# A change to a kernel

A Trainium2 kernel in raw Bass. Each change is traced through the code before it is run; then its result is given, and at the end why.

## The inputs

From the reference program:

~~~python
kernel_name = 'mk_adaln_d4_jaxref_r8_5d3a4a'
~~~

The reference program's inputs, by name, type and shape:

~~~text
L0_attn_x: float32 [1, 1024, 256]
L0_attn_Wq: float32 [1024, 256]
L0_attn_Wkv: float32 [2048, 256]
L0_attn_q_scale: float32 [128]
L0_attn_k_scale: float32 [128]
L0_attn_Wg: float32 [8, 256]
L0_attn_bg: float32 [8]
L0_attn_Wo: float32 [256, 1024]
L0_ffn_W_q: float32 [256, 128]
L0_ffn_keys: float32 [2, 64, 64]
L0_ffn_down_embed: float32 [512, 256]
L0_ffn_up_embed: float32 [512, 256]
L0_ffn_gate_w: float32 [256, 1024]
L0_ffn_up_w: float32 [256, 1024]
L0_ffn_down_w: float32 [1024, 256]
L0_c: float32 [1, 256]
L0_wmod: float32 [256, 1536]
L1_attn_Wq: float32 [256, 256]
L1_attn_bq: float32 [256]
L1_attn_Wk: float32 [256, 256]
L1_attn_bk: float32 [256]
L1_attn_Wv: float32 [256, 256]
L1_attn_bv: float32 [256]
L1_attn_Wbeta: float32 [256, 2]
L1_attn_bbeta: float32 [2]
L1_attn_Walpha: float32 [256, 2]
L1_attn_balpha: float32 [2]
L1_ffn_gate_weight: float32 [64, 256]
L1_ffn_gate_up_proj: float32 [64, 192, 256]
L1_ffn_down_proj: float32 [64, 256, 96]
L1_ffn_similarity: float32 [64, 64]
L1_c: float32 [1, 256]
L1_wmod: float32 [256, 1536]
L2_attn_Wq: float32 [256, 256]
L2_attn_Wk: float32 [256, 256]
L2_attn_Wv: float32 [256, 256]
L2_attn_Wo: float32 [256, 256]
L2_attn_conv_w: float32 [256, 1, 4]
L2_attn_conv_b: float32 [256]
L2_attn_Wig: float32 [256, 256]
L2_attn_big: float32 [256]
L2_attn_Wog: float32 [256, 256]
L2_attn_bog: float32 [256]
L2_attn_Wg: float32 [256, 16]
L2_attn_bg: float32 [16]
L2_attn_vnw: float32 [16]
L2_attn_vnb: float32 [16]
L2_attn_mnw: float32 [16]
L2_attn_mnb: float32 [16]
L2_attn_gnw: float32 [256]
L2_attn_gnb: float32 [256]
L2_attn_ln1w: float32 [256]
L2_attn_ln1b: float32 [256]
L2_attn_ln2w: float32 [256]
L2_attn_ln2b: float32 [256]
L2_attn_Wgate: float32 [256, 1024]
L2_attn_Wval: float32 [256, 1024]
L2_attn_Wout: float32 [1024, 256]
L2_ffn_gate_weight: float32 [8, 256]
L2_ffn_gate_w: float32 [8, 176, 256]
L2_ffn_up_w: float32 [8, 176, 256]
L2_ffn_down_w: float32 [8, 256, 176]
L2_ffn_sh_gate_w: float32 [352, 256]
L2_ffn_sh_up_w: float32 [352, 256]
L2_ffn_sh_down_w: float32 [256, 352]
L2_c: float32 [1, 256]
L2_wmod: float32 [256, 1536]
L3_attn_Wq: float32 [256, 2048]
L3_attn_Wk: float32 [256, 2048]
L3_attn_Wv: float32 [256, 2048]
L3_attn_Wo: float32 [2048, 256]
L3_attn_betas: float32 [1, 16, 1, 128]
L3_ffn_gate_w: float32 [8, 256]
L3_ffn_W: float32 [256, 256]
L3_ffn_atoms: float32 [64, 2048]
L3_ffn_expert_atom_weights: float32 [8, 64]
L3_ffn_importance: float32 [8, 2048]
L3_ffn_mask_idx: int32 [2048]
L3_c: float32 [1, 256]
L3_wmod: float32 [256, 1536]
~~~

## The kernel

This version passes the check below. Parts that the changes do not touch are left out, as marked.

~~~python
from contextlib import ExitStack, contextmanager
import numpy as np
import concourse.bass as bass
import concourse.mybir as mybir
F32 = mybir.dt.float32
F32R = mybir.dt.float32r
I32 = mybir.dt.int32
ACT = mybir.ActivationFunctionType
ALU = mybir.AluOpType
AX = mybir.AxisListType
P = 128
T = 1024
D = 256
DB = D // P
CH = 512
NCH = T // CH
TT = T // P
# ... lines 18 to 22 left out
        self.sem, self.done, self.turn, self.each, self.k = sem, 0, None, 0, 0
# ... lines 24 to 32 left out
        self.turn, self.each, self.k = turn, each, 0
    def leave(self, turns):
        assert self.k == self.each, (self.k, self.each)
        self.done, self.turn, self.k = self.done + turns * self.each, None, 0
class Core:
# ... lines 38 to 47 left out
        self.bank = ctx.enter_context(nc.psum_tensor("bank", [P, 8, CH], F32))
# ... lines 49 to 52 left out
    def sem(self, name):
        if self.local is None:
            return self.ctx.enter_context(self.nc.semaphore(name))
# ... lines 56 to 73 left out
def chunk(c):
    return slice(c * CH, (c + 1) * CH)
# ... lines 76 to 94 left out
class Modulations:
    def __init__(self, k, ctx):
        self.k = k
        self.cs = ctx.enter_context(k.nc.sbuf_tensor("cs", [P, 4 * DB], F32))
# ... lines 99 to 110 left out
    def on_scalar(self, act, layers):
        for n in layers:
            act.wait_ge(self.w_in[n], 16)
            for b in range(DB):
                act.activation(self.w[n][:, b], self.w[n][:, b], ACT.Identity,
                               scale=self.cs[:, n * DB + b:n * DB + b + 1]).then_inc(self.scaled, 1)
# ... lines 117 to 129 left out
        k, step, first, count = self.k, self.k.dve_chain, layers[0], len(layers)
# ... lines 131 to 135 left out
        for at in (SCALE_A, SCALE_B):
            s = mod[:, :, at:at + DB]
            step.link(dve, dve.tensor_scalar(s, s, 1.0, None, ALU.add))
        for at in (GATE_A, GATE_B):
# ... lines 140 to 174 left out
        self.k, self.src, self.dst, self.scale, self.shift = k, src, dst, scale, shift
        self.at = self.PIECES * k.calls.setdefault("layernorms", 0)
# ... lines 177 to 258 left out
        for half in range(2):
            self.load(sp, half, half)
def gated_units(k, name, weights, units, gate, src=None, rows=None, turn=1, rows_per_turn=0, owner=None,
# ... lines 262 to 274 left out
    with ExitStack() as ctx:
        def sb(n, shape, dt=F32):
            return ctx.enter_context(nc.sbuf_tensor(f"{name}_{n}", shape, dt))
# ... lines 278 to 424 left out
def owners(f, count=2):
    def pieces(j):
        out, at = [], j * P
        while at < (j + 1) * P:
            end = min((at // f + 1) * f, (j + 1) * P)
# ... lines 430 to 436 left out
def l0_attention(k, norm):
# ... lines 438 to 441 left out
    v_w_in, v_ready, v_copied, g_ready, gate_exp, gate_one, gates_ready, mask_ready, qscale_in = (
        k.sem("l0_" + n) for n in ("v_w_in", "v_ready", "v_copied", "g_ready", "gate_exp", "gate_one", "gates_ready",
                                   "mask_ready", "qscale_in"))
    qk_ready, sq_ready, ss_ready, ss_clamped, rn_ready, qk_normed, scores_ready, scores_read, best_ready, probs_exp, probs_ready = (
# ... lines 446 to 449 left out
    pt_ready, pt_copied, pt_odd_copied, o_ready, o_copied, vh_ready, y_ready, y_done = (
        k.sem("l0_" + n) for n in ("pt_ready", "pt_copied", "pt_odd_copied", "o_ready", "o_copied", "vh_ready", "y_ready", "y_done"))
    with ExitStack() as ctx:
        def sb(n, shape, dt=F32):
            return ctx.enter_context(nc.sbuf_tensor("l0_" + n, shape, dt))
# ... lines 455 to 472 left out
        pt = sb("pt", [P, TT, 2, P])
        o = sb("o", [P, H, T])
        def turned(n):
            return k.bank[:, 2 + n, :].rearrange("p (t a q) -> p t a q", t=2, a=2)
        with nc.Block() as block:
# ... lines 478 to 490 left out
            def _(pool):
# ... lines 492 to 502 left out
                def values(h):
                    pool.wait_ge(o_copied, h * 2 + 2)
                    pool.tensor_copy(vh[:], v[:, :, bass.ds(h * P, P)]).then_inc(vh_ready, 1)
# ... lines 506 to 517 left out
            def _(pe):
# ... lines 519 to 527 left out
                for t in range(TT):
                    if t % (TT // NCH) == 0:
                        pe.wait_ge(h_split, t // (TT // NCH) + 1)
                    for n in range(2):
# ... lines 532 to 539 left out
                        last.then_inc(v_ready, 1)
# ... lines 541 to 556 left out
                def turn_probs(h, part):
                    pe.wait_ge(probs_ready, h * 2 + (part + 1))
                    if part:
                        pe.wait_ge(pt_copied, h * 2 + 1)
                        pe.wait_ge(pt_odd_copied, h * 2 + 1)
                    for t in range(4 * part, 4 * part + 4):
                        for side in range(2):
                            at = (t % 2) * 256 + side * P
                            last = pe.transpose(k.bank[:, 2 + t // 2 % 2, at:at + P], sc[:, t, tile(side)],
                                                k.ident[:])
                        if t % 2:
                            last.then_inc(pt_ready, 1)
                def mix_values(h, part):
                    pe.wait_ge(pt_copied, h * 2 + (part + 1))
# ... lines 571 to 577 left out
                def head(h, final):
# ... lines 579 to 587 left out
                    if not final:
                        project(h + 1)
                        pe.wait_ge(scores_read, h + 1)
# ... lines 591 to 614 left out
            def _(act):
                act.wait_ge(v_w_in, 48)
                act.activation(wv_hi[:], wv[:], ACT.Identity).then_inc(wv_hi_ready, 1)
# ... lines 618 to 620 left out
                def high_parts(h):
                    act.wait_ge(w_in, h * 16 + 16)
                    act.activation(wqk_hi[:], wqk[:], ACT.Identity).then_inc(w_hi_ready, 1)
                norm.wait(act)
                for c in range(NCH):
                    act.activation(h_hi[:, :, chunk(c)], k.h[:, :, chunk(c)], ACT.Identity).then_inc(h_hi_ready, 1)
                high_parts(0)
                for j in range(2 * TT):
                    act.wait_ge(v_ready, j + 1)
# ... lines 630 to 632 left out
                act.activation(gates[:], gates[:], ACT.Exp, scale=-1.0).then_inc(gate_exp, 1)
# ... lines 634 to 637 left out
                def factors(h, n):
# ... lines 639 to 641 left out
                    act.activation(both, both, ACT.Exp, scale=-0.5).then_inc(rn_ready, 1)
                def head(h, final):
# ... lines 644 to 653 left out
                    for n in range(2):
# ... lines 655 to 657 left out
                        act.activation(pt[:, 4 * n:4 * n + 2], turned(0), ACT.Identity).then_inc(pt_copied, 1)
# ... lines 659 to 672 left out
            def _(dve):
# ... lines 674 to 702 left out
                def head(h, final):
# ... lines 704 to 709 left out
                    dve.sem_inc(scores_read, 1)
# ... lines 711 to 717 left out
                    for part in range(2):
# ... lines 719 to 722 left out
                        dve.tensor_tensor(s[:, four], s[:, four], over(st[:, 2, four], KW, 2), ALU.mult
                                          ).then_inc(probs_ready, 1)
                        if not final:
                            clamp(h + 1, 2 + part)
                    for n in range(2):
                        dve.wait_ge(pt_ready, h * 4 + (2 * n + 2))
                        dve.tensor_copy(pt[:, 4 * n + 2:4 * n + 4], turned(1)).then_inc(pt_odd_copied, 1)
# ... lines 730 to 747 left out
def l0_ffn(k, norm, mods):
    nc, d = k.nc, k.dram
    TOP, KEYS, E, EB = 8, 64, 512, 4
# ... lines 751 to 758 left out
    with ExitStack() as outer:
# ... lines 760 to 762 left out
        with ExitStack() as ctx:
            def sb(n, shape):
                return ctx.enter_context(nc.sbuf_tensor("l0f_" + n, shape, F32))
            wq = sb("wq", [P, DB, P])
            keys = sb("keys", [KEYS, 2, KEYS])
# ... lines 768 to 780 left out
            with nc.Block() as block:
# ... lines 782 to 785 left out
                def _(sp):
                    sp.dma_start(wq[:], d["l0f_wq"].rearrange("(b p) n -> p b n", p=P)).then_inc(w_in, 16)
                    sp.dma_start(keys[:], d["l0f_keys"].rearrange("g p n -> p g n")).then_inc(w_in, 16)
# ... lines 789 to 916 left out
def l1_attention(k, norm):
# ... lines 918 to 925 left out
    with ExitStack() as ctx:
        def sb(n, shape):
            return ctx.enter_context(nc.sbuf_tensor("l1_" + n, shape, F32))
# ... lines 929 to 949 left out
        at = sb("at", [P, TT, H, P])
# ... lines 951 to 957 left out
        with nc.Block() as block:
# ... lines 959 to 985 left out
            def _(pe):
# ... lines 987 to 1037 left out
                for t in range(TT - 1):
# ... lines 1039 to 1041 left out
                    if t % 2 or t == TT - 2:
                        last.then_inc(s["delta_ready"], 1)
# ... lines 1044 to 1056 left out
            def _(act):
# ... lines 1058 to 1060 left out
                act.activation(zt[:, 0], zt[:, 0], ACT.Exp, scale=-1.0).then_inc(s["z_exp"], 1)
# ... lines 1062 to 1073 left out
                act.activation(rn[:], rn[:], ACT.Exp, scale=-0.5).then_inc(s["k_rn_ready"], 1)
# ... lines 1075 to 1087 left out
            def _(dve):
# ... lines 1089 to 1126 left out
                keys = qkv[:, :, 1]
                dve.tensor_tensor(keys, keys, over(rn[:], P, 3), ALU.mult).then_inc(s["k_normed"], 1)
# ... lines 1129 to 1133 left out
                dve.tensor_tensor(kw[:], keys, over(te[:], P, 3), ALU.mult).then_inc(s["kw_ready"], 1)
                for t in range(TT - 1):
                    if t % 2 == 0:
                        dve.wait_ge(s["delta_ready"], t // 2 + 1)
# ... lines 1138 to 1156 left out
def l1_ffn(k, norm):
# ... lines 1158 to 1162 left out
    rows = nc.dram_tensor("l1f_token_weights", (E, T), F32, kind="Internal").ap()
    with ExitStack() as outer:
        weights = UnitWeights(k, outer, "l1m", d["l1f_win"], d["l1f_wout"])
        with ExitStack() as ctx:
            def sb(n, shape, dt=F32):
                return ctx.enter_context(nc.sbuf_tensor("l1f_" + n, shape, dt))
# ... lines 1169 to 1183 left out
            with nc.Block() as block:
                @block.sync
                def _(sp):
# ... lines 1187 to 1190 left out
                    sp.dma_start(rows, eff[:]).then_inc(s["stored"], 16)
# ... lines 1192 to 1231 left out
                def _(act):
# ... lines 1233 to 1236 left out
                    for a in range(2):
                        act.wait_ge(s["wt_ready"], a + 1)
                        act.activation(wt[:, a, :], k.bank[0:E, 2 + 2 * a:4 + 2 * a, :].rearrange("p n q -> p (n q)"),
                                       ACT.Identity).then_inc(s["wt_copied"], 1)
                    for c in range(NCH):
                        act.wait_ge(s["eff_ready"], c + 1)
                        act.activation(eff[:, chunk(c)], k.bank[0:E, 6 + c, :], ACT.Identity).then_inc(s["eff_copied"], 1)
# ... lines 1244 to 1287 left out
class HeadNorm:
    TILES = [(b, c) for b in range(DB) for c in range(NCH)]
    def __init__(self, k, ctx, name, buf, group, eps, var_bank, mean_bank=None, like=None):
        self.k, self.buf, self.group, self.eps = k, buf, group, eps
        self.var_bank, self.mean_bank = var_bank, mean_bank
        self.sq, self.rs = (like.sq, like.rs) if like else (
            ctx.enter_context(k.nc.sbuf_tensor(f"{name}_{n}", [P, DB, T], F32)) for n in ("square", "root"))
# ... lines 1295 to 1314 left out
    def root(self, act, n):
# ... lines 1316 to 1319 left out
        act.activation(r, r, ACT.Exp, scale=-0.5).then_inc(self.root_ready, 1)
def l2_attention(k, norm):
    nc, d = k.nc, k.dram
    HD, TAPS, PROJ = 16, 4, 6
    Q, K, V, IG, G, OG = range(PROJ)
# ... lines 1325 to 1328 left out
    with ExitStack() as outer:
# ... lines 1330 to 1336 left out
        with ExitStack() as ctx:
            def sb(n, shape):
                return ctx.enter_context(nc.sbuf_tensor("l2_" + n, shape, F32))
# ... lines 1340 to 1375 left out
            with ExitStack() as inner:
                norm1 = LayerNorm(k, inner, k.h, hp[:, :, TAPS - 1:], col("ln1w"), col("ln1b"))
                with nc.Block() as block:
# ... lines 1379 to 1381 left out
                    def _(act):
                        act.wait_ge(s["w_in"], 16)
                        act.activation(w_hi[:], w[:], ACT.Identity).then_inc(s["w_hi_ready"], 1)
# ... lines 1385 to 1390 left out
            with nc.Block() as block:
# ... lines 1392 to 1433 left out
                def _(act):
                    for c in range(NCH):
                        act.activation(h_hi[:, :, chunk(c)], hp[:, :, TAPS - 1 + c * CH:TAPS - 1 + (c + 1) * CH],
                                       ACT.Identity).then_inc(s["h_hi_ready"], 1)
# ... lines 1438 to 1455 left out
            keys = HeadNorm(k, ctx, "l2_keys", pr[:, K], hsum, 1, 4)
            values = HeadNorm(k, ctx, "l2_values", pr[:, V], hmean, 0, 0, 0)
# ... lines 1458 to 1460 left out
            with nc.Block() as block:
                @block.tensor
                def _(pe):
# ... lines 1464 to 1469 left out
                    for n in tiles:
                        pe.wait_ge(keys.root_ready, n + 1)
                        queries.var(pe, n)
                    for n in tiles:
                        pe.wait_ge(s["scanned"], n // NCH + 1)
# ... lines 1475 to 1511 left out
                def _(dve):
# ... lines 1513 to 1525 left out
                    for n in tiles:
                        dve.wait_ge(keys.root_ready, n + 1)
# ... lines 1528 to 1560 left out
def l2_ffn(k, norm):
    nc, d = k.nc, k.dram
    E, GROUPS, F, UNITS = 8, 4, 176, 14
    names = ("w_in", "logits_ready", "shifted", "probs_exp", "weights_ready", "wt_ready", "wt_copied", "stored")
    s = {n: k.sem("l2f_" + n) for n in names}
    rows = nc.dram_tensor("l2f_token_weights", (E + 1, T), F32, kind="Internal").ap()
    with ExitStack() as outer:
        weights = UnitWeights(k, outer, "l2e", d["l2f_win"], d["l2f_wout"])
        with ExitStack() as ctx:
            def sb(n, shape):
                return ctx.enter_context(nc.sbuf_tensor("l2f_" + n, shape, F32))
# ... lines 1572 to 1578 left out
            with nc.Block() as block:
                @block.sync
                def _(sp):
# ... lines 1582 to 1584 left out
                    sp.dma_start(rows, wt[:]).then_inc(s["stored"], 16)
# ... lines 1586 to 1602 left out
                def _(act):
# ... lines 1604 to 1608 left out
                    act.activation(wt[:], k.bank[0:E + 1, 1:3, :].rearrange("p n q -> p (n q)"), ACT.Identity
# ... lines 1610 to 1639 left out
        gated_units(k, "l2e", weights, UNITS, gate_col(k, 2, GATE_B), rows=rows, turn=UNITS,
                    owner=lambda j: routed(j) if j * P < E * F else shared)
def l3_attention(k, norm):
    nc, d = k.nc, k.dram
    H, HP, S = 16, 2, 64
    PAIRS, NS = H // HP, T // S
    R = S // H
    W1 = P + 1
    CHAIN = HP * (NS - 1)
    INV_SCALE = float(P) ** -0.5
    EVEN, ODD = slice(0, S), slice(S, P)
# ... lines 1651 to 1657 stand in the diff
             "probs_ready", "pt_ready", "pt_copied", "dot_ready", "dot_scaled", "mem_ready", "mem_copied",
             "read_ready", "inv_ready", "delta_ready", "turned", "reads_added", "y_ready", "x_added", "h_hi_ready",
             "h_split", "w_hi_ready", "w_split", "probs_zeroed")
    s = {n: k.sem("l3_" + n) for n in names}
    with ExitStack() as ctx:
        def sb(n, shape, dt=F32):
            return ctx.enter_context(nc.sbuf_tensor("l3_" + n, shape, dt))
        beta = sb("beta", [P, H])
        bt = sb("bt", [P, 2, HP])
        mask_all = sb("mask_all", [P, P])
        mask = sb("mask", [P, S])
        turn = sb("turn", [P, P])
# ... lines 1670 to 1674 left out
        nkt = sb("nkt", [P, HP, TT, 2, P])
        qk = sb("qk", [P, HP, 2, T])
        sg = sb("sg", [P, HP, TT, 4, S])
        keys = sb("keys", [P, HP, T])
# ... lines 1679 to 1681 left out
        dr = sb("dr", [P, HP, NS, P + 2])
        inv = sb("inv", [P, HP, 2])
        sc = sb("sc", [P, HP, TT, S])
        st = sb("st", [P, HP, 2, TT])
# ... lines 1686 to 1691 stand in the diff
        with nc.Block() as block:
            @block.sync
            def _(sp):
                sp.dma_start(beta[:], d["l3_betas"]).then_inc(s["betas_in"], 16)
# ... lines 1696 to 1700 left out
                with sp.Fori(1, PAIRS) as i:
# ... lines 1702 to 1704 left out
            def _(pool):
# ... lines 1706 to 1709 left out
                for half in HALF:
                    step.link(pool, pool.tensor_copy(mask[half], mask_all[half, half]))
                step.link(pool, pool.tensor_copy(turn[:].rearrange("p (o j r) -> p o j r", o=2, r=R),
# ... lines 1713 to 1715 left out
                step.link(pool, pool.memset(dr[:, :, :, P:P + 2], -1.0))
                pool.sem_inc(s["const_ready"], 1)
                for a in range(HP):
                    for half in (v[ODD, :, a, 0, :], v[EVEN, :, a, 1, :], nkt[ODD, a, :, 0, :],
                                 nkt[EVEN, a, :, 1, :]):
                        step.link(pool, pool.memset(half, 0.0))
                pool.sem_inc(s["zeroed"], 1)
                norm.wait(pool)
                pool.memset(norm.sq[:], 0.0).then_inc(s["probs_zeroed"], 1)
            @block.tensor
# ... lines 1726 to 1743 stand in the diff
                                    pe.wait_ge(s["scores_read"], i * HP + 1)
                            for q, (b, hq, wq) in enumerate(parts):
# ... lines 1746 to 1763 stand in the diff
                        pe.wait_ge(s["v_odd_copied"], i * 2 + (a + 1))
                        for t in range(TT):
                            last = pe.transpose(k.bank[:, V_BANKS[a] + t // 4, (t % 4) * P:(t % 4 + 1) * P],
                                                keys[:, a, tile(t)], k.ident[:])
                        last.then_inc(s["kt_ready"], 1)
                    def scores(a):
                        pe.wait_ge(s["qk_copied"], i * 8 + (4 + 4 * a))
                        if a:
                            pe.wait_ge(s["kt_even_copied"], i * HP + 1)
                            pe.wait_ge(s["kt_odd_copied"], i * HP + 1)
                        for t in range(TT):
                            for o, half in enumerate(HALF):
                                at = slice(t * P + o * S, t * P + (o + 1) * S)
                                last = pe.matmul(k.bank[half, SCORES[a], t * S:(t + 1) * S], qk[:, a, 1, at],
# ... lines 1778 to 1782 left out
                    def write_memory(n, a):
                        if n:
                            pe.wait_ge(s["delta_ready"], i * CHAIN + (HP * (n - 1) + a + 1))
                        else:
                            pe.wait_ge(s["kt_even_copied"], i * HP + (a + 1))
                            pe.wait_ge(s["kt_odd_copied"], i * HP + (a + 1))
                            pe.wait_ge(s["first_ready"], i + 1)
# ... lines 1790 to 1842 stand in the diff
                        first_divisor(a)
                    for a in range(HP):
                        write_memory(0, a)
# ... lines 1846 to 1869 stand in the diff
                pe.wait_ge(s["probs_zeroed"], 1)
                pair(0, True)
# ... lines 1872 to 1879 stand in the diff
                act.preload_act_table(ACT.Sigmoid)
                act.wait_ge(s["betas_in"], 16)
                act.activation(beta[:], beta[:], ACT.Sigmoid).then_inc(s["betas_ready"], 1)
                act.preload_act_table_set(EXP_LN)
                act.wait_ge(s["zeroed"], 1)
                norm.wait(act)
                act.activation(h_hi[:], k.h[:], ACT.Identity).then_inc(s["h_hi_ready"], 1)
                def high_part(i, b):
                    act.wait_ge(s["w_in"], i * 16 + 16)
                    act.activation(w_hi[:, b], w[:, b], ACT.Identity).then_inc(s["w_hi_ready"], 1)
                def pair(i, final):
                    def queries_keys(j):
                        a, n = j // 4, j % 4
                        act.wait_ge(s["qk_ready"], i * 8 + (j + 1))
                        if j >= 2:
                            act.wait_ge(s["sigma_ready"], i * 8 + (j - 1))
                        act.activation(e[:, n % 2, :], k.bank[:, 4 + n, :], ACT.Exp).then_inc(s["exp_ready"], 1)
                        act.activation(qk[:, a, n // 2, chunk(n % 2)], k.bank[:, 4 + n, :], ACT.Identity
                                       ).then_inc(s["qk_copied"], 1)
                    def values_copy(c):
                        at = V_BANKS[c]
                        act.wait_ge(s["v_ready"], i * 2 + (c + 1))
                        act.activation(v[EVEN, 4 * c:4 * c + 4, :, 0, :], k.bank[EVEN, at:at + 2, :].rearrange(
                            "p n (t a q) -> p (n t) a q", t=2, a=HP), ACT.Identity).then_inc(s["v_even_copied"], 1)
                    def keys_copy(a):
                        at = V_BANKS[a]
# ... lines 1906 to 1918 stand in the diff
                        act.activation(mem[:, a, (n + 1) % 2, 0:W1], k.bank[:, MEM + a, 0:W1], ACT.Identity
                                       ).then_inc(s["mem_copied"], 1)
                    def exponential(a):
                        act.wait_ge(s["shifted"], i * HP + (a + 1))
                        act.activation(sc[:, a], sc[:, a], ACT.Exp).then_inc(s["probs_exp"], 1)
                    def probs_copy(a, c):
# ... lines 1925 to 1961 stand in the diff
                    pair(i, False)
                pair(PAIRS - 1, True)
            @block.vector
            def _(dve):
# ... lines 1966 to 1972 left out
                def low_part(i, b):
                    dve.wait_ge(s["w_hi_ready"], i * DB + (b + 1))
                    dve.tensor_tensor(w_lo[:, b], w[:, b], w_hi[:, b].bitcast(F32), ALU.subtract
                                      ).then_inc(s["w_split"], 1)
                def add_projection(turn):
                    dve.wait_ge(s["y_ready"], turn)
                    for m in range(DB):
                        for a in range(HP):
                            xs = k.x[:, m, :].rearrange("p (g q) -> p g q", q=S)[:, :, bass.ds(
                                turn * (R * HP) + (R * a - R * HP), R)]
                            last = dve.scalar_tensor_tensor(
                                xs, k.bank[:, Y, m * P + a * S:m * P + (a + 1) * S].rearrange(
# ... lines 1985 to 1990 stand in the diff
                        dve.wait_ge(s["exp_ready"], i * 8 + (j + 1))
                        dve.tensor_scalar(e[:, n % 2, :], e[:, n % 2, :], 1.0, None, ALU.min).then_inc(s["capped"], 1)
                        dve.wait_ge(s["capped"], i * 8 + (j + 1))
                        dve.wait_ge(s["qk_copied"], i * 8 + (j + 1))
                        if n < 2:
                            dst, part = keys[:, a, chunk(n)], lambda ap: ap
                        else:
                            dst, part = sg[:, a, 4 * (n - 2):4 * (n - 1), 1:3, :], by_segment
                        dve.scalar_tensor_tensor(dst, part(qk[:, a, n // 2, chunk(n % 2)]), 1.0, part(e[:, n % 2, :]),
                                                 ALU.add, ALU.max).then_inc(s["sigma_ready"], 1)
                    def values_copy(c):
                        at = V_BANKS[c]
                        dve.wait_ge(s["v_ready"], i * 2 + (c + 1))
                        dve.tensor_copy(v[ODD, 4 * c:4 * c + 4, :, 1, :], k.bank[ODD, at:at + 2, :].rearrange(
                            "p n (t a q) -> p (n t) a q", t=2, a=HP)).then_inc(s["v_odd_copied"], 1)
                    def keys_copy(a):
                        at = V_BANKS[a]
                        dve.wait_ge(s["kt_ready"], i * HP + (a + 1))
                        dve.tensor_scalar(nkt[ODD, a, :, 1, :], k.bank[ODD, at:at + 2, :].rearrange(
                            "p n (t q) -> p (n t) q", q=P), -1.0, None, ALU.mult).then_inc(s["kt_odd_copied"], 1)
                    def read_scores(a):
                        dve.wait_ge(s["scores_ready"], i * HP + (a + 1))
                        dve.scalar_tensor_tensor(sc[:, a], k.bank[:, SCORES[a], :].rearrange("p (t q) -> p t q", q=S),
                                                 INV_SCALE, over(mask[:], TT), ALU.mult, ALU.add
                                                 ).then_inc(s["scores_read"], 1)
                    def largest(a):
                        dve.wait_ge(s["scores_read"], i * HP + (a + 1))
                        step.link(dve, dve.tensor_reduce(st[:, a, 0, :], sc[:, a], AX.X, ALU.max))
                    def shift(a):
                        dve.tensor_tensor(sc[:, a], sc[:, a], over(st[:, a, 0, :], S, 2), ALU.subtract
                                          ).then_inc(s["shifted"], 1)
                    def total(a):
                        dve.wait_ge(s["probs_exp"], i * HP + (a + 1))
                        step.link(dve, dve.tensor_reduce(st[:, a, 0, :], sc[:, a], AX.X, ALU.add))
                        step.link(dve, dve.reciprocal(st[:, a, 1, :], st[:, a, 0, :]))
                    def normalize(a, o):
                        half = HALF[o]
                        return dve.tensor_tensor(probs[half, a, :, half], sc[half, a], over(st[half, a, 1, :], S, 2),
                                                 ALU.mult)
                    def delta(n, a):
                        at = i * CHAIN + (HP * (n - 1) + a + 1)
                        dve.wait_ge(s["read_ready"], at)
                        dve.reciprocal(inv[:, a, n % 2:n % 2 + 1], k.bank[:, READ + a, P:P + 1]
                                       ).then_inc(s["inv_ready"], 1)
                        dve.wait_ge(s["inv_ready"], at)
# ... lines 2036 to 2087 stand in the diff
                with dve.Fori(1, PAIRS - 1) as i:
                    step.enter(i - 1, 8)
# ... lines 2090 to 2095 stand in the diff
    E, A, N = 8, 64, 2048
    COPIES, K3 = (0, 32, 64), 96
    LOW_VAL, LOW_RT = slice(64, 96), slice(32, 64)
    UNITS = N // P
    PAIRS = UNITS // 2
    names = ("w_in", "idx_in", "ea_in", "iota_ready", "logits_ready", "shifted", "probs_exp", "weights_ready",
             "rt_ready", "rt_copied", "ea_shifted", "ea_exp", "ea_ready", "eat_ready", "eat_copied", "imp_ready",
             "delta_ready", "values_ready", "pick_made", "put_made", "up_ready", "copied", "gated", "hi_ready",
# ... lines 2104 to 2106 left out
    with ExitStack() as ctx:
        def sb(n, shape, dt=F32):
            return ctx.enter_context(nc.sbuf_tensor("l3f_" + n, shape, dt))
# ... lines 2110 to 2132 left out
        g = sb("g", [P, NCH, CH])
        a = sb("a", [P, NCH, CH])
        a_hi, a_lo = (sb("a_" + n, [P, NCH, CH], F32R) for n in ("hi", "lo"))
        h_hi, h_lo = (sb("h_" + n, [P, DB, T], F32R) for n in ("hi", "lo"))
        with nc.Block() as block:
# ... lines 2138 to 2158 left out
            def _(pe):
# ... lines 2160 to 2167 left out
                def dense(n):
                    mm, c = n // NCH, n % NCH
# ... lines 2170 to 2172 left out
                def deltas(n):
                    if n >= 2:
                        pe.wait_ge(s["values_ready"], n - 1)
                    pe.matmul(k.bank[0:K3, n % 2, :], eat[:], atoms[:, chunk(n)], start=True, stop=True
                              ).then_inc(s["delta_ready"], 1)
# ... lines 2178 to 2195 left out
                pe.wait_ge(s["h_split"], NCH)
# ... lines 2197 to 2230 left out
            def _(act):
# ... lines 2232 to 2252 left out
                for n in range(N // CH):
                    act.wait_ge(s["values_ready"], n + 1)
                    act.activation(val_all[:, chunk(n)], imp[:, chunk(n)], ACT.Identity).then_inc(s["val_hi_ready"], 1)
                def high(i, n, first=False):
# ... lines 2257 to 2259 left out
                    act.activation(a_hi[:, n % 2, :], a[:, n % 2, :], ACT.Identity).then_inc(s["hi_ready"], 1)
# ... lines 2261 to 2272 left out
            def _(dve):
# ... lines 2274 to 2308 left out
                for n in range(N // CH):
                    dve.wait_ge(s["delta_ready"], n + 1)
# ... lines 2311 to 2358 left out
                dve.wait_ge(s["summed"], 4 * PAIRS)
# ... lines 2360 to 2385 left out
        for n, (layer, part, half) in enumerate(steps):
# ... lines 2387 to 2479 left out
~~~

## The check

Each version is built for the chip and then run in the instruction-level simulator with its race detector on. The run must end, and the outputs must be finite and agree with the reference within bounds. A version can fail by a data race, a semaphore race, a deadlock, NaN or inf, wrong values, a read of memory that it has not written, or a refusal by the build. The simulator fills memory that was never written with NaN and refuses most reads of bytes that still belong to an earlier tile.

## Change 1, to the kernel above

~~~diff
--- before.py
+++ after.py
@@ -1651,7 +1651,8 @@
     HALF = (EVEN, ODD)
     MEM, READ, Y, SCORES = 4, 6, 3, (5, 0)
     V_BANKS = (0, 2)
-    Y_AT = (0, 5, 10, 15, 20, 24, 28, 32)
+    Y_PARTS = 32
+    LAST = TT - 1
     names = ("betas_in", "betas_ready", "wo_in", "w_in", "const_ready", "zeroed", "v_ready", "v_even_copied",
              "v_odd_copied", "qk_ready", "qk_copied", "exp_ready", "capped", "sigma_ready", "keys_placed", "kt_ready",
              "kt_even_copied", "kt_odd_copied", "first_ready", "scores_ready", "scores_read", "shifted", "probs_exp",
@@ -1686,6 +1687,7 @@
         probs = norm.sq[:].rearrange("p a (t q) -> p a t q", q=P)
         pt = qk[:, :, 0, :].rearrange("p a (t q) -> p a t q", q=P)
         att = k.h
+        att_by_half = k.h[:].rearrange("p a (t o q) -> p a o t q", o=2, q=S)
         att_by_row = k.h[:].rearrange("p a (g j r) -> p (a g) j r", j=H, r=R)
         def by_segment(ap):
             return ap.rearrange("p (t o q) -> p t o q", o=2, q=S)
@@ -1726,18 +1728,31 @@
             def _(pe):
                 norm.on_tensor(pe)
                 norm.wait(pe)
-                def project_out(turn, part):
-                    if part == 0:
-                        pe.wait_ge(s["reads_added"], turn * 4)
-                    for mj in range(Y_AT[part], Y_AT[part + 1]):
+                def project_out(turn, begin, end):
+                    if begin == 0:
+                        pe.wait_ge(s["reads_added"], turn * 8)
+                    for mj in range(begin, end):
                         m, j = mj // H, mj % H
                         last = pe.matmul(k.bank[:, Y, m * P:(m + 1) * P], wo[:, j, tile(m)], att_by_row[:, :, j, :],
                                          start=(j == 0), stop=(j == H - 1))
-                    if part == len(Y_AT) - 2:
+                    if end == Y_PARTS:
                         last.then_inc(s["y_ready"], 1)
+                def turn_reads(i, a, begin, end):
+                    if begin == 0:
+                        for o in range(2):
+                            pe.wait_ge(s["dot_scaled" if a else "pt_copied"], i * 4 + (2 + o + 1))
+                    if begin == LAST:
+                        pe.wait_ge(s["reads_added"], i * 8 + (2 * a + 2))
+                    for t in range(begin, end):
+                        pe.wait_ge(s["delta_ready"], i * CHAIN + (HP * 2 * t + a + 1))
+                        for o, half in enumerate((ODD, EVEN)):
+                            last = pe.matmul(k.bank[:, 2 * a + o, t * S:(t + 1) * S], dr[half, a, 2 * t + o, 0:P],
+                                             turn[half, half], start=True, stop=True)
+                    if end >= LAST:
+                        last.then_inc(s["turned"], 1)
                 def pair(i, first):
-                    def projections(a):
-                        for n in range(4):
+                    def projections(a, chunks):
+                        for n in chunks:
                             if a:
                                 pe.wait_ge(s["qk_copied"], i * 8 + (n + 1))
                                 if n == SCORES[0] - MEM:
@@ -1746,18 +1761,15 @@
                                 last = pe.matmul(k.bank[:, 4 + n, :], wq[:, b, tile(2 * a + 1 - n // 2)],
                                                  hq[:, b, chunk(n % 2)], start=(q == 0), stop=(q == len(parts) - 1))
                             last.then_inc(s["qk_ready"], 1)
-                    def values():
-                        for t in range(TT):
-                            at = V_BANKS[t // 4] + t // 2 % 2
-                            if not first and t == 0:
-                                pe.wait_ge(s["reads_added"], i * 4 - 2)
-                            if not first and t == 4:
-                                pe.wait_ge(s["reads_added"], i * 4)
+                    def values(c):
+                        if not first:
+                            pe.wait_ge(s["reads_added"], i * 8 - (1 - c))
+                        for t in range(4 * c, 4 * c + 4):
+                            at = V_BANKS[c] + t // 2 % 2
                             for n, (b, hq, wq) in enumerate(parts):
                                 last = pe.matmul(k.bank[:, at, (t % 2) * 256:(t % 2 + 1) * 256], hq[:, b, tile(t)],
                                                  wq[:, b, 4 * P:6 * P], start=(n == 0), stop=(n == len(parts) - 1))
-                            if t % 4 == 3:
-                                last.then_inc(s["v_ready"], 1)
+                        last.then_inc(s["v_ready"], 1)
                     def keys_by_token(a):
                         pe.wait_ge(s["sigma_ready"], i * 8 + (4 * a + 2))
                         pe.wait_ge(s["v_even_copied"], i * 2 + (a + 1))
@@ -1790,53 +1802,72 @@
                         pe.matmul(k.bank[:, MEM + a, 0:W1], nkt[:, a, n // 2, n % 2, :], dr[:, a, n, 0:W1], start=False,
                                   stop=False, skip_group_check=True).then_inc(s["mem_ready"], 1)
                     def read_memory(n, a):
-                        if n == 1:
-                            pe.wait_ge(s["sigma_ready"], i * 8 + 8)
-                            pe.wait_ge(s["keys_placed"], i * HP + (a + 1))
+                        if n in (1, NS // 2):
+                            pe.wait_ge(s["sigma_ready"], i * 8 + (4 * a + 3 + n // (NS // 2)))
+                            pe.wait_ge(s["keys_placed"], i * 4 + (2 * a + 1 + n // (NS // 2)))
                         pe.wait_ge(s["mem_copied"], i * CHAIN + (HP * (n - 1) + a + 1))
                         at = 2 * (n % 2)
                         pe.matmul(k.bank[:, READ + a, 0:W1], sg[:, a, n // 2, at:at + 2, :], mem[:, a, n % 2, 0:W1],
                                   start=True, stop=True).then_inc(s["read_ready"], 1)
                     def turn_probs(a, c):
-                        if c == 0:
-                            pe.wait_ge(s["probs_ready"], i * HP + (a + 1))
-                            pe.wait_ge(s["scores_read"], i * HP + 2)
+                        pe.wait_ge(s["probs_ready"], i * HP + (a + 1))
+                        pe.wait_ge(s["scores_read"], i * HP + 2)
                         if a:
                             pe.wait_ge(s["pt_copied"], i * 4 + (c + 1))
                         for t in range(4 * c, 4 * c + 4):
                             last = pe.transpose(k.bank[:, c, (t % 4) * P:(t % 4 + 1) * P], probs[:, a, t, :], turn[:])
                         last.then_inc(s["pt_ready"], 1)
-                    def local_attention(a, c):
-                        pe.wait_ge(s["pt_copied"], i * 4 + (2 * a + c + 1))
+                    def local_attention(a):
+                        pe.wait_ge(s["pt_copied"], i * 4 + (2 * a + 2))
                         if a:
-                            pe.wait_ge(s["dot_scaled"], i * 4 + (c + 1))
-                        elif 2 + c == Y and not first:
+                            pe.wait_ge(s["dot_scaled"], i * 4 + 2)
+                        elif not first:
                             pe.wait_ge(s["x_added"], i)
-                        for t in range(4 * c, 4 * c + 4):
-                            for o in range(2):
-                                at = (t % 4) * P + o * S
-                                last = pe.matmul(k.bank[:, 2 + c, at:at + S], v[:, t, a, o, :],
-                                                 pt[:, a, t, o * S:(o + 1) * S], start=True, stop=True)
+                        for t in range(TT):
+                            for o, half in enumerate(HALF):
+                                last = pe.matmul(k.bank[:, 2 + o, t * S:(t + 1) * S], v[half, t, a, o, :],
+                                                 pt[half, a, t, half], start=True, stop=True)
                         last.then_inc(s["dot_ready"], 1)
-                    def turn_reads(a, c, segments):
-                        if segments[0] == 0:
-                            pe.wait_ge(s["pt_copied"], i * 4 + (2 + a + 1))
-                        if segments[0] == 8:
-                            pe.wait_ge(s["dot_scaled"], i * 4 + (2 + a + 1))
-                        for n in segments:
-                            if n:
-                                pe.wait_ge(s["delta_ready"], i * CHAIN + (HP * (n - 1) + a + 1))
-                            at = (n % 8) * S
-                            last = pe.matmul(k.bank[:, 2 * c + a, at:at + S], dr[:, a, n, 0:P], turn[:, HALF[1 - n % 2]],
-                                             start=True, stop=True)
-                        if segments[-1] % 8 == 7:
-                            last.then_inc(s["turned"], 1)
+                    def before_write(n):
+                        if n <= 6 and not first:
+                            project_out(i, 5 * n - 5, 5 * n - 2)
+                        if n == 7:
+                            if not first:
+                                project_out(i, Y_PARTS - 2, Y_PARTS)
+                            turn_probs(0, 0)
+                        if n == 8:
+                            local_attention(0)
+                        if n == 9:
+                            turn_probs(1, 0)
+                        if n == 10:
+                            turn_reads(i, 0, 0, 5)
+                        if n == 11:
+                            local_attention(1)
+                        if n == 12:
+                            turn_reads(i, 0, 5, 6)
+                        if n == 13:
+                            turn_reads(i, 1, 0, 6)
+                        if n == 14:
+                            turn_reads(i, 0, 6, LAST)
+                            turn_reads(i, 1, 6, LAST)
+                    def after_write(n):
+                        if n <= 6 and not first:
+                            project_out(i, 5 * n - 2, 5 * n)
+                        if n == 7:
+                            turn_probs(0, 1)
+                        if n == 9:
+                            turn_probs(1, 1)
                     pe.wait_ge(s["w_split"], i * DB + DB)
-                    projections(0)
-                    values()
+                    projections(0, (0,))
+                    if not first:
+                        for a in range(HP):
+                            turn_reads(i - 1, a, LAST, TT)
+                    projections(0, (1, 2, 3))
+                    values(0)
                     scores(0)
+                    values(1)
                     keys_by_token(0)
-                    projections(1)
+                    projections(1, range(4))
                     keys_by_token(1)
                     scores(1)
                     for a in range(HP):
@@ -1846,24 +1877,11 @@
                     for n in range(1, NS):
                         for a in range(HP):
                             read_memory(n, a)
-                        if n <= 7 and not first:
-                            project_out(i, n - 1)
-                        if n in (8, 10):
-                            for c in range(NCH):
-                                turn_probs((n - 8) // 2, c)
-                        if n in (9, 11):
-                            local_attention(0, (n - 9) // 2)
-                        if n in (12, 13):
-                            local_attention(1, n - 12)
-                        if n in (14, 15):
-                            turn_reads(n - 14, 0, range(0, 8))
+                        before_write(n)
                         if n < NS - 1:
                             for a in range(HP):
                                 write_memory(n, a)
-                    for a in range(HP):
-                        turn_reads(a, 1, range(8, NS - 1))
-                    for a in range(HP):
-                        turn_reads(a, 1, range(NS - 1, NS))
+                            after_write(n)
                 parts = [(b, hq, wq) for b in range(DB) for hq, wq in ((h_hi, w_hi), (h_hi, w_lo), (h_lo, w_hi))]
                 pe.wait_ge(s["zeroed"], 1)
                 pe.wait_ge(s["h_split"], 1)
@@ -1872,8 +1890,9 @@
                 pe.wait_ge(s["wo_in"], 16)
                 with pe.Fori(1, PAIRS) as i:
                     pair(i, False)
-                for part in range(len(Y_AT) - 1):
-                    project_out(PAIRS, part)
+                for a in range(HP):
+                    turn_reads(PAIRS - 1, a, LAST, TT)
+                project_out(PAIRS, 0, Y_PARTS)
             @block.scalar
             def _(act):
                 norm.on_scalar(act)
@@ -1906,13 +1925,9 @@
                         act.wait_ge(s["kt_ready"], i * HP + (a + 1))
                         act.activation(nkt[EVEN, a, :, 0, :], k.bank[EVEN, at:at + 2, :].rearrange(
                             "p n (t q) -> p (n t) q", q=P), ACT.Identity, scale=-1.0).then_inc(s["kt_even_copied"], 1)
-                        if a == 0:
-                            act.activation(nkt[ODD, a, :, 1, :], k.bank[ODD, at:at + 2, :].rearrange(
-                                "p n (t q) -> p (n t) q", q=P), ACT.Identity, scale=-1.0
-                                ).then_inc(s["kt_odd_copied"], 1)
-                    def place_keys(a):
-                        act.wait_ge(s["sigma_ready"], i * 8 + (4 * a + 2))
-                        act.activation(sg[:, a, :, 0::3, :], by_segment(keys[:, a]), ACT.Identity
+                    def place_keys(a, c):
+                        act.wait_ge(s["sigma_ready"], i * 8 + (4 * a + c + 1))
+                        act.activation(sg[:, a, 4 * c:4 * c + 4, 0::3, :], by_segment(keys[:, a, chunk(c)]), ACT.Identity
                                        ).then_inc(s["keys_placed"], 1)
                     def mem_copy(n, a):
                         act.wait_ge(s["mem_ready"], i * CHAIN + (HP * n + a + 1))
@@ -1925,37 +1940,39 @@
                         act.wait_ge(s["pt_ready"], i * 4 + (2 * a + c + 1))
                         act.activation(pt[:, a, 4 * c:4 * c + 4, :].rearrange("p t q -> p (t q)"), k.bank[:, c, :],
                                        ACT.Identity).then_inc(s["pt_copied"], 1)
-                    def dot_scale(a, c):
-                        act.wait_ge(s["dot_ready"], i * 4 + (2 * a + c + 1))
-                        act.activation(att[:, a, chunk(c)], k.bank[:, 2 + c, :], ACT.Identity, scale=bt[:, 1, a:a + 1]
-                                       ).then_inc(s["dot_scaled"], 1)
+                    def dot_scale(a):
+                        act.wait_ge(s["dot_ready"], i * HP + (a + 1))
+                        for o in range(2):
+                            act.activation(att_by_half[:, a, o], k.bank[:, 2 + o, :].rearrange("p (t q) -> p t q", q=S),
+                                           ACT.Identity, scale=bt[:, 1, a:a + 1]).then_inc(s["dot_scaled"], 1)
                     for j in range(4):
                         queries_keys(j)
-                    place_keys(0)
+                    for c in range(NCH):
+                        place_keys(0, c)
                     values_copy(0)
+                    exponential(0)
                     values_copy(1)
-                    exponential(0)
+                    act.activation(dr[:, :, 0, 0:P], v[:, 0, :, 0, :], ACT.Identity, scale=-1.0
+                                   ).then_inc(s["first_ready"], 1)
                     keys_copy(0)
                     for j in range(4, 8):
                         queries_keys(j)
                     keys_copy(1)
-                    act.activation(dr[:, :, 0, 0:P], v[:, 0, :, 0, :], ACT.Identity, scale=-1.0
-                                   ).then_inc(s["first_ready"], 1)
-                    place_keys(1)
+                    place_keys(1, 0)
                     for n in range(NS - 1):
                         for a in range(HP):
                             mem_copy(n, a)
-                        if n == 2:
+                        if n == 0:
+                            place_keys(1, 1)
+                        if n in (2, 4) and not final:
+                            high_part(i + 1, (n - 2) // 2)
+                        if n == 5:
                             exponential(1)
-                        if n in (3, 5) and not final:
-                            high_part(i + 1, (n - 3) // 2)
-                        if n in (8, 10):
+                        if n in (7, 9):
                             for c in range(NCH):
-                                probs_copy((n - 8) // 2, c)
-                        if n in (9, 11):
-                            dot_scale(0, (n - 9) // 2)
-                        if n in (12, 13):
-                            dot_scale(1, n - 12)
+                                probs_copy((n - 7) // 2, c)
+                        if n in (8, 11):
+                            dot_scale((n - 8) // 3)
                 for b in range(DB):
                     high_part(0, b)
                 with act.Fori(0, PAIRS - 1) as i:
@@ -1985,6 +2002,14 @@
                                     "p (g n) -> p g n", n=R), gate_col(k, 3, GATE_A)[:, m:m + 1], xs,
                                 ALU.mult, ALU.add)
                     last.then_inc(s["x_added"], 1)
+                def add_reads(i, a, begin, end):
+                    dve.wait_ge(s["turned"], i * 4 + ((3 if end == TT else 1) + a))
+                    dve.wait_ge(s["dot_scaled"], i * 4 + 4)
+                    for o in range(2):
+                        rows = att_by_half[:, a, o, begin:end, :]
+                        dve.scalar_tensor_tensor(rows, k.bank[:, 2 * a + o, begin * S:end * S].rearrange(
+                            "p (t q) -> p t q", q=S), bt[:, 0, a:a + 1], rows, ALU.mult, ALU.add
+                            ).then_inc(s["reads_added"], 1)
                 def pair(i, first, final):
                     def sigma(j):
                         a, n = j // 4, j % 4
@@ -2036,52 +2061,54 @@
                         dve.scalar_tensor_tensor(dr[:, a, n, 0:P], k.bank[:, READ + a, 0:P],
                                                  inv[:, a, n % 2:n % 2 + 1], v[:, n // 2, a, n % 2, :], ALU.mult,
                                                  ALU.subtract).then_inc(s["delta_ready"], 1)
-                    def add_reads(a, c):
-                        dve.wait_ge(s["turned"], i * 4 + (2 * c + a + 1))
-                        rows = att[:, a, chunk(c)]
-                        dve.scalar_tensor_tensor(rows, k.bank[:, 2 * c + a, :], bt[:, 0, a:a + 1], rows, ALU.mult,
-                                                 ALU.add).then_inc(s["reads_added"], 1)
-                    for j in range(4):
+                    for j in range(2):
+                        sigma(j)
+                        if j == 0 and not first:
+                            for a in range(HP):
+                                add_reads(i - 1, a, LAST, TT)
+                    for j in range(2, 4):
                         sigma(j)
                     if not first:
-                        dve.wait_ge(s["reads_added"], i * 4)
+                        dve.wait_ge(s["reads_added"], i * 8)
                     step.link(dve, dve.tensor_copy(bt[:, 0, :], beta[:, bass.ds(i * HP, HP)]))
                     step.link(dve, dve.tensor_scalar(bt[:, 1, :], bt[:, 0, :], -1.0, 1.0, ALU.mult, ALU.add))
                     values_copy(0)
-                    values_copy(1)
                     read_scores(0)
                     largest(0)
                     shift(0)
-                    for j in range(4, 6):
-                        sigma(j)
-                    total(0)
-                    normalize(0, 0)
-                    normalize(0, 1).then_inc(s["probs_ready"], 1)
-                    for j in range(6, 8):
+                    values_copy(1)
+                    keys_copy(0)
+                    for j in range(4, 7):
                         sigma(j)
                     keys_copy(1)
-                    read_scores(1)
+                    sigma(7)
                     for n in range(1, NS):
                         for a in range(HP):
                             delta(n, a)
                         if n == 1:
+                            read_scores(1)
+                        if n == 2:
                             largest(1)
-                        if n == 2:
+                        if n == 3:
+                            total(0)
+                        if n == 4:
                             shift(1)
-                        if n == 4:
+                        if n == 5:
+                            normalize(0, 0)
+                        if n == 6:
+                            normalize(0, 1).then_inc(s["probs_ready"], 1)
                             total(1)
-                        if n == 5:
+                        if n == 7:
+                            if not first:
+                                add_projection(i)
                             normalize(1, 0)
-                        if n == 6:
+                        if n == 8:
                             normalize(1, 1).then_inc(s["probs_ready"], 1)
-                        if n in (7, 9) and not final:
-                            low_part(i + 1, (n - 7) // 2)
-                        if n == 8 and not first:
-                            add_projection(i)
-                    dve.wait_ge(s["dot_scaled"], i * 4 + 4)
-                    for c in range(NCH):
-                        for a in range(HP):
-                            add_reads(a, c)
+                        if n in (9, 11) and not final:
+                            low_part(i + 1, (n - 9) // 2)
+                        if n == NS - 2:
+                            add_reads(i, 0, 0, LAST)
+                    add_reads(i, 1, 0, LAST)
                 for b in range(DB):
                     low_part(0, b)
                 pair(0, True, False)
@@ -2090,6 +2117,8 @@
                     pair(i, False, False)
                 step.leave(PAIRS - 2)
                 pair(PAIRS - 1, False, True)
+                for a in range(HP):
+                    add_reads(PAIRS - 1, a, LAST, TT)
                 add_projection(PAIRS)
 def l3_ffn(k, norm):
     nc, d = k.nc, k.dram
~~~

### Trace

1. Hunks in order.
- Names: `Y_AT` goes; `Y_PARTS=32` and `LAST=7` come. `att_by_half` is a view of `k.h`.
- PE `project_out(begin,end)` counts `reads_added` by 8 per turn. `turn_reads` moves out of `pair`: K=64 halves, banks 2a+o, semaphore `turned`.
- PE `projections(a, chunks)` and `values(c)` with new `reads_added` thresholds.
- PE `read_memory` waits at n=1 and n=8. `local_attention(a)` uses half rows, banks 2 and 3. `before_write`/`after_write` are added, and the last turn is deferred to the next pair.
- ACT: the odd `keys_copy(0)` goes, `place_keys(a,c)` is split, `dot_scale(a)` does two halves, and `exponential(0)` and the `dr[:, :, 0, 0:P]` copy move earlier.
- DVE: `add_reads(i,a,begin,end)`, an added `keys_copy(0)`, and softmax pieces at new n. The epilogue adds the last reads.

2. `reads_added` counts. Per pair DVE issues add_reads(i,0,0,7), (i,1,0,7), then (i,0,7,8), (i,1,7,8), each +2, so 8. `values(0)` waits 8i-1, which covers a=0's 8i-2, the last reader of banks 0 and 1. `values(1)` waits 8i, covering banks 2 and 3. `turn_reads` at LAST waits 8i+2 and 8i+4, the first-part reads of its own banks. `project_out` waits 8·turn. All agree.

3. `turned`: +1 for (i,0,6,7), (i,1,6,7), (i,0,7,8), (i,1,7,8). DVE waits 4i+1+a or 4i+3+a, which matches. Piece (5,6) and piece (0,6) of a=1 end below LAST and add nothing. Delta for t is segment 2t+1, count `HP*2*t+a+1`; t=6 needs segment 13 at n=14, t=7 needs segment 15. Nothing waits on its own future.

4. Do K=64 products lose terms? For even n, `sg` slots 0:2 are keys then queries, so query reads lie on ODD; for odd n they lie on EVEN. `(ODD, EVEN)` matches. `turn` is filled per 64-block (partly unseen), and v and probs are zero off their half. `turn_reads` puts row 64 into bank 2a and row 0 into bank 2a+1; `local_attention` puts row 0 into bank 2 and row 64 into bank 3. No unwaited pair of row tiles shares a bank: a=1 reads enter banks 2 and 3 after `dot_scaled` 4i+3 and 4i+4. Operand pairs start on equal partitions.

5. Addresses: position in `k.h` = 128t+64o+q; bank 2+o column 64t+q goes to `att_by_half[:, a, o]`. `add_reads` uses the same slices.

6. Early `projections(0,(0,))` writes bank 4. Its last reader is mem_copy(14,0), for which read_memory(15,0) waited. Banks 5, 6 and 7 follow the turn_reads, whose delta_ready waits cover segment 15 for both heads. Closed.

7. `read_memory`: n=1 waits sigma 4a+3 and keys_placed 2a+1; n=8 waits 4a+4 and 2a+2. Placement order (0,0),(0,1),(1,0),(1,1) gives 1 to 4. Segments 1..7 use t 0..3, the first chunk. place_keys(1,1) follows mem_copy(0), which needs only write_memory(0). No cycle.

8. Softmax and output. scores(0) gives read_scores(0), shift, exponential(0), and values(1) does not depend on these. shift(1) at DVE n=4 feeds exponential(1) at ACT n=5, and total(1) at DVE n=6 needs it. probs_ready 1 comes after delta 6 for PE n=7, and 2 after delta 8 for PE n=9. probs_copy at ACT n=7 and 9 feeds PE n=8, 10 and 11. `project_out` ranges at n=1..6 are 0..30, then 30..32; y_ready then lets add_projection at DVE n=7 raise x_added for PE n=8. Step links stay 2+2+4=8. No hang.

9. Odd keys: DVE keys_copy(0) waits kt_ready 2i+1; PE keys_by_token(0) needs v_even, v_odd 2i+1 and sigma 2, all earlier. keys_copy(1) after sigma(6) has the sigma 6 that keys_by_token(1) wants. Closed.

10. The moved copy on ACT: `act.activation(dr[:, :, 0, 0:P], v[:, 0, :, 0, :], ...)`. Who writes its input? The ODD half is the Pool's zeros. The EVEN half at t=0 is written by ACT's own `values_copy(0)`, `v[EVEN, 0:4, :, 0, :]`, incrementing `v_even_copied`. Is anything ordering the two? Formerly keys_copy(0) stood between, waiting kt_ready, and PE's keys_by_token(0) had waited `v_even_copied` 2i+1, so the chain closed.

11. Now between them stand exponential(0), waiting `shifted` 2i+1, and values_copy(1), waiting `v_ready` 2i+2. Shift comes from DVE read_scores(0), from PE scores(0), whose wait is qk_copied 8i+4, before values_copy(0) on ACT. values(1) waits only `reads_added` 8i, nothing in pair 0. DVE's own values_copy(0) waits v_ready. None waits `v_even_copied` 2i+1, so no chain carries that write's completion to the read, already in pair 0.

12. Does ACT's queue order close it? The Trainium skill's Vector engine page says a same-engine read-after-write is not made safe by order, naming a ScalarE accumulator output used as a scale as read stale, and that AWS's compiler wants a semaphore there. It also says one intervening DVE op removed the staleness on silicon; two ACT instructions intervene here, so values would likely be right. This code, however, waits on its own semaphores (`capped`, `inv_ready`, `scores_read`), and waits `reads_added` before rewriting `bt` although sigma(1..3) lie between. Distance is not what it relies on.

13. Remaining: dot_scale writes att after PE's project_out, through dot_ready. The pt overwrite in the next pair follows dot_ready. ACT's reuse of `e` follows sigma 8 through read_memory(8,1) and mem_ready. These close.

14. Counts, banks, thresholds and indices hold. The exposed place is ACT's `dr` segment 0 copy reading `v[EVEN, 0]` behind its own unawaited write. On every schedule that pair lacks a semaphore chain, so the forecast is a reported data race in the first pair. The residual doubt is whether the detector treats spaced ACT instructions as ordered.

Verdict before the run: it fails with a data race (chance of passing: 33 in 100).

### Result

The version failed with a data race.

~~~text
RaceCondition: Single-core race (core 0)
READ(l3_v) without proper synchronization with prior op WRITE(l3_v) which is Activation instruction #981, but this READ is only synchronized with Activation instructions through #978.
Prior Instruction I-6728 : ACT Activation wait:S[l3_v_ready]>=R[Activation_tmp_6725] out=[dt.float32@l3_v_set:[[4096, 64], [256, 8], [1, 128]]] in=[dt.float32@bank_set:[[4096, 64], [1, 1024]], 0, 1, 0] func=ActivationFunctionType.Identity  update:S[l3_v_even_copied]++1
Current Instruction I-6735 : ACT Activation out=[dt.float32@l3_dr_set:[[4160, 128], [2080, 2], [1, 128]]] in=[dt.float32@l3_v_set:[[4096, 128], [256, 2], [1, 128]], 0, -1, 0] func=ActivationFunctionType.Identity  update:S[l3_first_ready]++1
~~~

## Trying a fix

Steps 10 and 11 found it: prior I-6728, Activation #981, is `values_copy(0)`; current I-6735 is the moved `l3_dr` copy, synchronized only through #978. ACT must wait for `v_even_copied` at `i * 2 + 1`; waiting before `values_copy(1)` keeps the early copy.

~~~diff
--- before.py
+++ after.py
@@ -1952,4 +1952,5 @@
                     values_copy(0)
                     exponential(0)
+                    act.wait_ge(s["v_even_copied"], i * 2 + 1)
                     values_copy(1)
                     act.activation(dr[:, :, 0, 0:P], v[:, 0, :, 0, :], ACT.Identity, scale=-1.0
~~~

The wait counts the completion of `values_copy(0)`, so the write of `v[EVEN, 0]` is finished before the `dr` copy reads it. The increment to `i * 2 + 2` follows the wait, so no semaphore race arises, and the awaited increment is already queued ahead, so no deadlock. No count or space changes. The remaining risk is a second race hidden by the first, in left-out lines or among the many moved softmax and read pieces. Chance of passing: 82 in 100.

The patched version passed the check.

The pass confirms that the added wait removes the reported race and that none of the checked faults showed behind it; the patched version was not run on a chip. "ACT must wait for `v_even_copied`" is too strong: `keys_copy(0)` ahead of the read would order it too. The wait cures the fault and keeps the early copy, but it also holds `values_copy(1)`, which does not need it.

## Why change 1 failed

The rule that decides the case comes from the message: the checker does not take ACT's queue order as ordering a read behind the engine's own earlier write. Before the change, `keys_copy(0)` and its wait on `kt_ready` protected the copy. The Vector engine page measured one intervening DVE op as removing the staleness; here two ACT instructions intervene, so harm on a chip is unclear.

The trace in hindsight. The forecast was right, by the real cause. Steps 10 and 11 decided it: they found the lost `kt_ready` chain and traced `shifted` back to `qk_copied` 8i+4. That increment belongs to the last instruction of `queries_keys(3)`; two `place_keys` copies follow before `values_copy(0)`, which accounts for the distance of three in the message. The result settles the doubt of step 14: the checker does not take spaced ACT instructions as ordered. The message does not print which pair raced. Step 4's filling of `turn` rested on partly unseen lines. The pass of the patched version agrees with the counts of steps 2, 3, 6, 7, 8 and 9 in the simulator.

To carry over. When an instruction moves earlier on its own engine's queue, list the waits it jumped over and check that one of those left still leads back to the completion of each write it reads, those of its own engine included.
